# Vector-engine waits around the shared `turned` transpose buffer in the per-tile pipeline

A Trainium2 kernel in raw Bass, reviewed for correctness before it was run.

## The reference

~~~python
import numpy as np
import jax
import jax.numpy as jnp
def _softmax(x, axis=-1):
    return jax.nn.softmax(x, axis=axis)
def _gelu(x):
    return jax.nn.gelu(x, approximate=True)
def _silu(x):
    return jax.nn.silu(x)
def _sigmoid(x):
    return jax.nn.sigmoid(x)
def _layernorm(x, axis=-1, eps=1e-05):
    m = jnp.mean(x, axis=axis, keepdims=True)
    v = jnp.var(x, axis=axis, keepdims=True)
    return (x - m) / jnp.sqrt(v + eps)
def _scatter_add(tgt, idx, src, axis=0):
    return tgt.at[idx].add(src)
def _segment_sum(src, seg, n):
    return jax.ops.segment_sum(src, seg, n)
kernel_name = 'mk_xattn_ffn_d1_seqx_r2_da9967'
def setup_inputs(seed: int=0):
    np.random.seed(seed)
    _w = jnp.asarray
    def _rec_inputs():
        import jax
        import jax.numpy as jnp
        _rk = jax.random.key(seed)
        x = 0.0002279 + 0.9999 * jax.random.normal(jax.random.fold_in(_rk, 1), (16, 1024, 512), jnp.float32)
        _lenS = 1024 - jax.random.randint(jax.random.fold_in(_rk, 7), (16,), 0, max(1, 1024 // 4) + 1, jnp.int32)
        _lenS2 = 64 - jax.random.randint(jax.random.fold_in(_rk, 8), (16,), 0, max(1, 64 // 4) + 1, jnp.int32)
        _ctx_1024P = jax.random.normal(jax.random.fold_in(_rk, 11), (16, 16, 512), jnp.float32)
        _ctx_1024c = jax.random.dirichlet(jax.random.fold_in(_rk, 511), 0.3 * jnp.ones((16,), jnp.float32), (16, 64))
        _ctx_1024t = jnp.einsum('bsk,bkd->bsd', _ctx_1024c, _ctx_1024P)
        _ctx_1024t = _ctx_1024t * jax.lax.rsqrt(jnp.mean(jnp.square(_ctx_1024t)) + 1e-12) * 0.953939
        ctx_1024 = -0.000392918 + 0.999932 * (_ctx_1024t + 0.3 * jax.random.normal(jax.random.fold_in(_rk, 611), (16, 64, 512), jnp.float32))
        fside_Bx16_0 = 0.119436 + 0.907674 * jax.random.normal(jax.random.fold_in(_rk, 12), (16, 16), jnp.float32)
        return (x, ctx_1024, fside_Bx16_0)
    x, ctx_1024, fside_Bx16_0 = _rec_inputs()
    def _L0_xattn_setup():
        import jax, jax.numpy as jnp
        import numpy as np
        DIM = 512
        HEADS = 16
        DIM_HEAD = 64
        INNER = HEADS * DIM_HEAD
        EPS = 1e-05
        def layernorm(x, w, b):
            mu = jnp.mean(x, axis=-1, keepdims=True)
            var = jnp.mean(jnp.square(x - mu), axis=-1, keepdims=True)
            return (x - mu) * jax.lax.rsqrt(var + EPS) * w + b
        key = jax.random.key(seed)
        ks = jax.random.split(key, 9)
        b, n1, n2 = (4, 2048, 128)
        x = jax.random.normal(ks[0], (b, n1, DIM), dtype=jnp.float32)
        latents = jax.random.normal(ks[1], (b, n2, DIM), dtype=jnp.float32)
        shift = jax.random.normal(ks[2], (b, HEADS), dtype=jnp.float32)
        scale = jax.random.normal(ks[3], (b, HEADS), dtype=jnp.float32)
        s = 1.0 / np.sqrt(DIM)
        Wq = jax.random.normal(ks[4], (DIM, INNER), dtype=jnp.float32) * s
        Wkv = jax.random.normal(ks[5], (DIM, 2 * INNER), dtype=jnp.float32) * s
        Wout = jax.random.normal(ks[6], (INNER, DIM), dtype=jnp.float32) * (1.0 / np.sqrt(INNER))
        ln1_w = jnp.ones((DIM,), jnp.float32)
        ln1_b = jnp.zeros((DIM,), jnp.float32)
        ln2_w = jnp.ones((DIM,), jnp.float32)
        ln2_b = jnp.zeros((DIM,), jnp.float32)
        return {'x': x, 'latents': latents, 'shift': shift, 'scale': scale, 'ln1_w': ln1_w, 'ln1_b': ln1_b, 'ln2_w': ln2_w, 'ln2_b': ln2_b, 'Wq': Wq, 'Wkv': Wkv, 'Wout': Wout}
    _L0_xattn_all = _L0_xattn_setup()
    _L0_xattn_in = {k: v for k, v in _L0_xattn_all.items() if k in ('ln1_w', 'ln1_b', 'ln2_w', 'ln2_b', 'Wq', 'Wkv', 'Wout')}
    del _L0_xattn_all
    def _L0_ffn_setup():
        import jax, jax.numpy as jnp
        import numpy as np
        D_MODEL = 512
        key = jax.random.key(seed)
        k_x, k_w, k_a1, k_a2 = jax.random.split(key, 4)
        x = jax.random.normal(k_x, (4, 1024, D_MODEL), dtype=jnp.float32)
        weight = jax.random.normal(k_w, (D_MODEL, D_MODEL), dtype=jnp.float32) * 0.02
        aux_weight1 = jax.random.normal(k_a1, (D_MODEL, D_MODEL), dtype=jnp.float32) * 0.02
        aux_weight2 = jax.random.normal(k_a2, (D_MODEL, D_MODEL), dtype=jnp.float32) * 0.02
        bias = jnp.zeros((D_MODEL,), dtype=jnp.float32)
        return {'x': x, 'weight': weight, 'aux_weight1': aux_weight1, 'aux_weight2': aux_weight2, 'bias': bias}
    _L0_ffn_all = _L0_ffn_setup()
    _L0_ffn_in = {k: v for k, v in _L0_ffn_all.items() if k in ('weight', 'aux_weight1', 'aux_weight2', 'bias')}
    del _L0_ffn_all
    return {'x': x, 'ctx_1024': ctx_1024, 'fside_Bx16_0': fside_Bx16_0, 'L0_xattn_ln1_w': _L0_xattn_in['ln1_w'], 'L0_xattn_ln1_b': _L0_xattn_in['ln1_b'], 'L0_xattn_ln2_w': _L0_xattn_in['ln2_w'], 'L0_xattn_ln2_b': _L0_xattn_in['ln2_b'], 'L0_xattn_Wq': _L0_xattn_in['Wq'], 'L0_xattn_Wkv': _L0_xattn_in['Wkv'], 'L0_xattn_Wout': _L0_xattn_in['Wout'], 'L0_ffn_weight': _L0_ffn_in['weight'], 'L0_ffn_aux_weight1': _L0_ffn_in['aux_weight1'], 'L0_ffn_aux_weight2': _L0_ffn_in['aux_weight2'], 'L0_ffn_bias': _L0_ffn_in['bias']}
def reference(x, ctx_1024, fside_Bx16_0, L0_xattn_ln1_w, L0_xattn_ln1_b, L0_xattn_ln2_w, L0_xattn_ln2_b, L0_xattn_Wq, L0_xattn_Wkv, L0_xattn_Wout, L0_ffn_weight, L0_ffn_aux_weight1, L0_ffn_aux_weight2, L0_ffn_bias):
    import jax
    import jax.numpy as jnp
    def _L0_xattn_ref(x, latents, shift, scale, ln1_w, ln1_b, ln2_w, ln2_b, Wq, Wkv, Wout):
        import jax, jax.numpy as jnp
        import numpy as np
        DIM = 512
        HEADS = 16
        DIM_HEAD = 64
        INNER = HEADS * DIM_HEAD
        EPS = 1e-05
        def layernorm(x, w, b):
            mu = jnp.mean(x, axis=-1, keepdims=True)
            var = jnp.mean(jnp.square(x - mu), axis=-1, keepdims=True)
            return (x - mu) * jax.lax.rsqrt(var + EPS) * w + b
        b = x.shape[0]
        xn = layernorm(x, ln1_w, ln1_b)
        ln = layernorm(latents, ln2_w, ln2_b)
        q = ln @ Wq
        kv = xn @ Wkv
        k, v = jnp.split(kv, 2, axis=-1)
        q = q.reshape(b, -1, HEADS, DIM_HEAD)
        k = k.reshape(b, -1, HEADS, DIM_HEAD)
        v = v.reshape(b, -1, HEADS, DIM_HEAD)
        q = q * (1.0 + scale[:, None, :, None]) + shift[:, None, :, None]
        attn_scale = DIM_HEAD ** (-0.5)
        qk = jnp.einsum('bihd,bjhd->bhij', q.astype(jnp.float32), k.astype(jnp.float32)) * attn_scale
        attn = jax.nn.softmax(qk, axis=-1).astype(v.dtype)
        out = jnp.einsum('bhij,bjhd->bihd', attn, v)
        out = out.reshape(b, -1, INNER)
        return out @ Wout
    def _L0_ffn_ref(x, weight, aux_weight1, aux_weight2, bias):
        import jax, jax.numpy as jnp
        import numpy as np
        D_MODEL = 512
        h = jnp.einsum('btc,cd->btd', x, weight)
        h = jnp.einsum('btc,cd->btd', h, aux_weight1)
        h = jnp.einsum('btc,cd->btd', h, aux_weight2)
        return jnp.tanh(h + bias)
    x = x + _L0_xattn_ref(ctx_1024, _layernorm(x, axis=-1), fside_Bx16_0, fside_Bx16_0, L0_xattn_ln1_w, L0_xattn_ln1_b, L0_xattn_ln2_w, L0_xattn_ln2_b, L0_xattn_Wq, L0_xattn_Wkv, L0_xattn_Wout)
    x = x + _L0_ffn_ref(_layernorm(x, axis=-1), L0_ffn_weight, L0_ffn_aux_weight1, L0_ffn_aux_weight2, L0_ffn_bias)
    return x
_drawn_inputs = setup_inputs
def setup_inputs(seed=0):
    import zlib
    import numpy as np
    out = dict(_drawn_inputs(seed))
    spreads = {'L0_xattn_ln1_w': (1.0, 0.2),
     'L0_xattn_ln1_b': (0.0, 0.1),
     'L0_xattn_ln2_w': (1.0, 0.2),
     'L0_xattn_ln2_b': (0.0, 0.1),
     'L0_ffn_bias': (0.0, 0.1)}
    factors = {}
    for name, (base, spread) in spreads.items():
        noise = np.random.default_rng([zlib.crc32(name.encode()), seed]).standard_normal(out[name].shape)
        drawn = base * np.exp(spread * noise) if base else spread * noise
        out[name] = jnp.asarray(drawn.astype(out[name].dtype))
    for name, factor in factors.items():
        out[name] = (out[name] * factor).astype(out[name].dtype)
    return out
~~~

## The kernel before

This version failed with a data race:

~~~text
RaceCondition: Single-core race (core 0)
WRITE(turned) without proper synchronization with prior op READ(turned) which is DVE instruction #184, but this WRITE is only synchronized with DVE instructions through #182.
Prior Instruction I-4256 : DVE TensorTensor wait:S[s_pTh1]>=2 out=[dt.float32r@pT_lo_set+512:[[1024, 128], [1, 512]]] in=[dt.float32@turned_set:[[512, 128], [1, 512]], dt.float32@pT_hi_set+512:[[1024, 128], [1, 512]]] op=AluOpType.subtract  update:S[s_pTl1]++1
Current Instruction I-4270 : DVE StreamTranspose wait:S[s_x2Tl]>=R[DVE_tmp_4262] out=[dt.float32@turned_set:[[512, 128], [1, 512]]] in=[dt.float32@x2_moved_set:[[512, 128], [32, 4], [128, 4], [1, 32]]]  update:S[s_x2t]++1
~~~

Parts that the change does not touch are left out, as marked.

~~~python
from contextlib import ExitStack
import numpy as np
import concourse.bass as bass
from concourse import mybir
F32 = mybir.dt.float32
F32R = mybir.dt.float32r
ALU = mybir.AluOpType
ACT = mybir.ActivationFunctionType
AX_XY = mybir.AxisListType.XY
P = 128
BANK = 512
EPS = 1e-5
B, ROWS, D = 16, 1024, 512
CTX, H, DH = 64, 16, 64
INNER = H * DH
PAIRS = H // 2
DC = D // P
TPB = ROWS // P
T = B * TPB
RING = 8
SCALE = DH ** -0.5
assert DH == CTX == P // 2 and D == BANK and INNER == 2 * BANK and TPB == 8 == RING
def build(nc, x, x_turned, ctx_rows, fs_cols, ln1_w, ln1_b, ln2_w, ln2_b, wqT, wkv, wout, ffn_wT, aux1T, aux2,
          ffn_bias, ident_in, out):
    p_scratch = nc.dram_tensor("p_scratch", (2, P, INNER), F32, kind="Internal").ap()
    x2_scratch = nc.dram_tensor("x2_scratch", (2, P, D), F32, kind="Internal").ap()
    kv_scratch = nc.dram_tensor("kv_scratch", (2, PAIRS, P, B, CTX), F32, kind="Internal").ap()
# ... lines 28 to 30 left out
    with ExitStack() as ctx:
        def sb(name, cols, dt=F32):
            return ctx.enter_context(nc.sbuf_tensor(name, [P, cols], dt))
        def sem(name):
            return ctx.enter_context(nc.semaphore(name))
# ... lines 36 to 44 left out
        with nc.sbuf_tensor("stage_more", [P, 4 * D], F32) as stage_more:
# ... lines 46 to 76 left out
        S = [take(INNER) for _ in range(2)]
# ... lines 78 to 84 left out
        banks = [ctx.enter_context(nc.psum_tensor(f"bank{i}", [P, BANK], F32)) for i in range(8)]
# ... lines 86 to 88 left out
        bias_ps = (O_ps, spare_ps)
        def at_least(eng, s, n):
            if not isinstance(n, int) or n > 0:
                eng.wait_ge(s, n)
# ... lines 93 to 103 left out
        RING_W = 5
# ... lines 105 to 108 left out
        WQ, WO = pairs_of(wqT), pairs_of(wout)
# ... lines 110 to 114 left out
        WV_FIRST = len(chunks)
        chunks += [(wk_v[1, k], M_hi, M_lo, k * 1024, "w3") for k in range(4)]
        WQ_FIRST = len(chunks)
        chunks += [(WQ[g], Wq_hi, Wq_lo, g * 1024, "w3") for g in range(4)]
        chunks += [(WO[g], Wo_hi, Wo_lo, g * 1024, "k") for g in range(4)]
        CHUNKS = len(chunks)
        turn_bank, prod_ps = banks[0:4], banks[4:8]
        CTX_TILES = B * CTX // P
# ... lines 123 to 138 left out
        for n in range(4 * PAIRS):
            pe_steps += [("kv", n)] + ([("turn", 4 + n // 2)] if n in (1, 3, 5, 7) else [])
            steps += [("kv", n)] + beside.get(n, [])
        kv_where = lambda n: ((n // 8) % 2, n // 16, n % 8)
# ... lines 143 to 145 left out
        CENTERED = {c: n for n, c in enumerate((4, 5, *range(WQ_FIRST, WQ_FIRST + 4)))}
# ... lines 147 to 154 left out
        def evacuated(step, i):
            if step == "turn":
                cut = lambda y: y.rearrange("p (k r) -> p k r", k=DC)
                return [cut(y[:, :])[:, :, i * P:(i + 1) * P] for y in (N_hi, N_lo)] + [cut(turn_bank[i % 4][:])]
            hi, lo, col = (Wq_hi, Wq_lo, 2048) if step == "a12" else (W3_hi, W3_lo, 0)
            return [y[:, col + i * D:col + (i + 1) * D] for y in (hi, lo)] + [prod_ps[i][:]]
        sems_of = {"a12": s_a12, "w3": s_w3, "turn": s_turn}
        ctx_t = ctx_rows.rearrange("(n p) d -> n p d", p=P)
        def setup_sp(sp):
            def load_chunk(c):
                at_least(sp, s_slo, c - RING_W + 1)
                dst, src = stage[c % RING_W], chunks[c][0]
                if len(src.shape) == 3:
# ... lines 168 to 183 left out
            for step, i in steps:
                if step == "split" and i + RING_W < CHUNKS:
                    load_chunk(i + RING_W)
                if step == "load":
                    sp.wait_ge(s_turn[0], i - 2)
                    load_ctx(i)
                if step == "split" and i == 0:
                    load_ctx(2)
                if step == "w3" and i == 0:
                    load_row(ln2_w, ln2_w_row, s_rows)
                    load_row(ln2_b, ln2_b_row, s_rows)
# ... lines 195 to 216 left out
        def setup_pool(pool):
# ... lines 218 to 221 left out
            for step, i in steps:
                if step == "stats":
                    pool.wait_ge(s_cv, i + 1)
                    at_least(pool, s_cz, i)
                    pool.tensor_tensor(rs1[:], var1[:], minus_half[:], ALU.pow).then_inc(s_crs, 1)
                if step == "norm":
# ... lines 228 to 246 left out
        def setup_act(act):
            for step, i in steps:
                if step == "split":
                    _, hi, _, col, gate = chunks[i]
                    if i in CENTERED:
                        act.wait_ge(s_wc, CENTERED[i] + 1)
                    else:
                        act.wait_ge(s_stage[i % RING_W], 16 * (i // RING_W + 1))
                    if gate == "w3":
# ... lines 256 to 264 left out
                if step == "kv":
                    act.wait_ge(s_kv, i + 1)
                    at_least(act, s_kvst[i % 2], 16 * (i // 2))
                    act.copy(kv_out[i % 2], prod_ps[i % 4][:]).then_inc(s_kvo, 1)
                if step == "k0":
# ... lines 270 to 273 left out
        def setup_dve(dve):
# ... lines 275 to 280 left out
            for step, i in steps:
                if step == "stats":
                    at_least(dve, s_cz, i)
                    dve.wait_ge(s_ctx[i % 3], 16 * (i // 3 + 1))
                    dve.bn_stats(bn1, ctx_in[i % 3]).then_inc(s_cbn, 1)
# ... lines 286 to 304 left out
                if step == "fold":
# ... lines 306 to 311 left out
                    for k in range(2):
                        at_least(dve, s_bq, 2 * i + k)
                        dve.scalar_tensor_tensor(out=ctx_in[2], in0=src[:, k * D:(k + 1) * D], scalar=1.0,
                                                 in1=ln2_b_row, op0=ALU.mult, op1=ALU.mult,
# ... lines 316 to 319 left out
                if step == "center":
                    dve.wait_ge(s_stage[i % RING_W], 16 * (i // RING_W + 1))
                    if i >= WQ_FIRST:
                        dve.wait_ge(s_fold, i - WQ_FIRST + 1)
                    at_least(dve, s_wc, CENTERED[i] - 1)
                    for k in range(2):
                        n = 2 * CENTERED[i] + k
                        at_least(dve, s_wag, n)
                        dve.bn_stats(bn_w, stage[i % RING_W][:, k * D:(k + 1) * D]).then_inc(s_wbn, 1)
                        dve.wait_ge(s_wbn, n + 1)
# ... lines 330 to 341 left out
        def setup_pe(pe):
            for step, i in pe_steps:
# ... lines 344 to 366 left out
                if step == "turn":
                    if i == 0:
                        pe.wait_ge(s_ident, 16)
                    at_least(pe, s_turn[2], i - 3)
                    pe.wait_ge(s_czb, i + 1)
                    for k in range(DC):
                        tr = pe.transpose(turn_bank[i % 4][:, k * P:(k + 1) * P], ctx_in[i % 3][:, k * P:(k + 1) * P], ident)
                    tr.then_inc(s_turn[0], 1)
                if step == "kv":
# ... lines 376 to 382 left out
                    if i < 4:
                        pe.wait_ge(s_w3[2], i + 1)
                    else:
                        pe.wait_ge(s_kvo, i - 3)
                    w = (M_hi, M_lo) if which else (Wo_hi, Wo_lo)
                    st = lambda y, k: y[:, k * INNER + p * P:k * INNER + (p + 1) * P]
                    mo = lambda y, k: y[:, k * 1024 + half * BANK:k * 1024 + (half + 1) * BANK]
# ... lines 390 to 399 left out
        s_xTh, s_xTl = sem("s_xTh"), sem("s_xTl")
        s_x2Th, s_x2Tl = sem("s_x2Th"), sem("s_x2Tl")
        s_sc, s_sb, s_mx, s_sub, s_ex = two("s_sc"), two("s_sb"), two("s_mx"), two("s_sub"), two("s_ex")
        s_sum, s_inv, s_p = two("s_sum"), two("s_inv"), two("s_p")
        s_pw, s_pr = two("s_pw"), two("s_pr")
        s_pt, s_pTh, s_pTl = two("s_pt"), two("s_pTh"), two("s_pTl")
        s_o, s_x2, s_f, s_fb, s_th, s_y = (sem(n) for n in ("s_o", "s_x2", "s_f", "s_fb", "s_th", "s_y"))
        s_m, s_mh, s_mr, s_mq, s_mlg, s_mlv = (sem(n) for n in ("s_m", "s_mh", "s_mr", "s_mq", "s_mlg", "s_mlv"))
# ... lines 408 to 425 left out
        def load_x(sp, u, r):
            at_least(sp, s_xout[r], 2 * (u - r) if not isinstance(u, int) else 16 * (u // RING))
            sp.dma_start(xr[r], x_t[bass.ds(u, 1), :, :].rearrange("o p d -> (o p) d")).then_inc(s_xin[r], 16)
        def load_xT(sp, u, r):
            at_least(sp, s_xTl, u - 1)
            sp.dma_start(xT[r], xT_t[bass.ds(u, 1), :, :].rearrange("o p c -> (o p) c")).then_inc(s_xT[r], 16)
        def x_loaded(eng, u, r):
# ... lines 433 to 436 left out
        def load_k(sp, b):
            at_least(sp, s_vp, b)
            load_kv(sp, 0, b, s_kin)
        def load_v(sp, b):
# ... lines 441 to 456 left out
        def k_prepare_act(act, b):
            at_least(act, s_bi[1], b)
            act.wait_ge(s_ku, b + 1)
            act.copy(ku_hi[:], kus).then_inc(s_kuh, 1)
            at_least(act, s_n, 8 * b)
            act.wait_ge(s_ks, b + 1)
            for half in range(2):
# ... lines 464 to 479 left out
        def m_bank_read(pe, b8, c):
            if c % 2:
                pe.wait_ge(s_mlv, b8 + c // 2 + 1)
            else:
                pe.wait_ge(s_mr, 2 * b8 + c + 1)
                pe.wait_ge(s_mq, b8 + c // 2 + 1)
        def fold_m_pe(pe, b8, cs, free=lambda c: None):
            for c in cs:
                if c == 0:
                    pe.wait_ge(s_kp, b8 // 8 + 1)
                if c < 4:
                    free(c)
                else:
                    m_bank_read(pe, b8, c - 4)
                dc, g = m_where(c)
# ... lines 495 to 515 left out
        def m_dve(dve, b8, cs):
            for c in cs:
                k = c // 2
                rest = in_pairs((m_rest_v if c % 2 else m_rest_g)[k % 2])
                if c == 1:
                    dve.wait_ge(s_kul, b8 // 8 + 1)
                if k >= 2:
                    dve.wait_ge(s_mlv if c % 2 else s_mlg, b8 + k - 1)
                dve.wait_ge(s_mh, 2 * b8 + c + 1)
                dve.tensor_tensor(rest, m_ps(c, 0), m_part(M_hi, c, F32), ALU.subtract).then_inc(s_mr, 1)
# ... lines 526 to 534 left out
        def fold_n_pe(pe, b8, ps, free):
            pe.wait_ge(s_vp, b8 // 8 + 1)
            for p in ps:
                if p < 4:
                    free(p)
                else:
                    pe.wait_ge(s_nl, b8 + p - 3)
                mo = lambda y: y[:, p * D:(p + 1) * D]
# ... lines 543 to 561 left out
        def layernorm_stats(act, src, st, var, eps, s_sum, s_mean, s_sq, s_var, s_rs, u, mul):
            act.activation(junk_ps[:], src, ACT.Identity, accum_out=st[:, 0:1]).then_inc(s_sum, 1)
            act.wait_ge(s_sum, u + 1)
            act.activation(st[:, 1:2], st[:, 0:1], ACT.Identity, scale=-1.0 / D).then_inc(s_mean, 1)
            act.wait_ge(s_mean, u + 1)
            act.activation(junk_ps[:], src, ACT.Square, bias=st[:, 1:2], accum_out=st[:, 2:3]).then_inc(s_sq, 1)
            act.wait_ge(s_sq, u + 1)
            at_least(act, s_rs, u)
            act.activation(var[:], st[:, 2:3], ACT.Identity, bias=eps[:], scale=mul / D).then_inc(s_var, 1)
        def ln1_stats(act, u, r):
            x_loaded(act, u, r)
            layernorm_stats(act, xr[r], st1, var1, eps1, s_xsum1, s_mean1, s_sq1, s_var1, s_rs1, u, 1.0 + EPS)
        def pow1(pool, u):
            pool.wait_ge(s_var1, u + 1)
            at_least(pool, s_sb[1], u)
            pool.tensor_tensor(rs1[:], var1[:], minus_half[:], ALU.pow).then_inc(s_rs1, 1)
        def xT_split_hi(act, u, r):
            act.wait_ge(s_xT[r], 8 * (u - r) + 16)
            at_least(act, s_sc[1], u)
            act.copy(xT_hi[:], xT[r]).then_inc(s_xTh, 1)
        def xT_split_lo(eng, u, r):
            eng.wait_ge(s_xTh, u + 1)
            at_least(eng, s_sc[1], u)
            eng.tensor_tensor(xT_lo[:], xT[r], xT_hi[:].bitcast(F32), ALU.subtract).then_inc(s_xTl, 1)
        def parts(t, m):
            known = isinstance(t, int)
            return dict(scores=not known or t < T, following=not known or t + 1 < T,
                        attn=not known or 1 <= t <= T, x2=not known or 2 <= t <= T + 1, ffn=not known or t >= 3,
                        fold_m=m == 7 and (not known or t + 1 < T), fold_n=m == 0 and (not known or t < T),
                        more=not known or t + TPB < T)
        def ended(t, m):
            return not isinstance(t, int) or t >= 3
        def slot_sp(sp, t, m):
            has = parts(t, m)
            fetch = not isinstance(t, int) or t + 2 < T
            if has["x2"]:
                sp.wait_ge(s_x2, t - 1)
                sp.dma_start(x2_scratch[m % 2], xr[(m - 2) % RING]).then_inc(s_x2w, 16)
            if fetch:
                load_xT(sp, t + 2, m % 2)
            if has["more"] and m == 3:
                load_k(sp, (t + 5) // 8)
            if has["more"] and m == 5:
                load_v(sp, (t + 3) // 8)
            if has["x2"]:
                sp.wait_ge(s_x2w, 16 * (t - 1))
                for a in range(4):
                    src = x2_scratch[m % 2].rearrange("(g r) (a c) -> a r g c", g=4, a=4)[a]
                    dst = x2_moved[a * J2:(a + 1) * J2, :].rearrange("p (g c) -> p g c", g=4)
                    sp.dma_start(dst, src).then_inc(s_x2r, 16)
            if has["scores"]:
                for q in range(2):
                    sp.wait_ge(s_p[q], t + 1)
                    sp.dma_start(p_scratch[m % 2][:, q * BANK:(q + 1) * BANK], half_of(S[m % 2], q)).then_inc(s_pw[q], 16)
                for q in range(2):
                    sp.wait_ge(s_pw[q], 16 * t + 16)
                    at_least(sp, s_pt[q], t)
                    for a in range(4):
                        src = p_scratch[m % 2].rearrange("(g r) (q a c) -> q a r g c", g=4, q=2, a=4)[q, a]
                        dst = half_of(p_moved, q)[a * J2:(a + 1) * J2, :].rearrange("p (g c) -> p g c", g=4)
                        sp.dma_start(dst, src).then_inc(s_pr[q], 16)
            if has["ffn"]:
                sp.wait_ge(s_y, t - 2)
                r = (m - 3) % RING
                sp.dma_start(out_t[bass.ds(t - 3, 1), :, :].rearrange("o p d -> (o p) d"), xr[r]).then_inc(s_xout[r], 16)
            if fetch:
                load_x(sp, t + 2, (m + 2) % RING)
        def slot_pe(pe, t, m):
            has = parts(t, m)
            first = isinstance(t, int) and t == 0
            if has["scores"]:
                pe.wait_ge(s_xTh, t + 1)
                for q in range(2):
                    if m == 0:
                        pe.wait_ge(s_mlg, t + 4 * q + 4)
                        pe.wait_ge(s_mlv, t + 4 * q + 4)
                        m_bank_read(pe, t, 12 + q)
                    if m == 1:
                        pe.wait_ge(s_nl, t + 4 + q)
                    at_least(pe, s_sb[q], t)
                    mo = lambda y, k: y[:, k * INNER + q * BANK:k * INNER + (q + 1) * BANK]
                    st = lambda y, k: y[:, k * P:(k + 1) * P]
                    passes(pe, S_ps[q][:], [(st(xT_hi, k), st(xT_lo, k), mo(M_hi, k), mo(M_lo, k)) for k in range(DC)],
                           (lambda: pe.wait_ge(s_xTl, t + 1)) if q == 0 else None).then_inc(s_sc[q], 1)
            def chain():
                pe.wait_ge(s_x2Th, t - 2)
                at_least(pe, s_fb, t - 3)
                st = lambda y, k: y[:, k * P:(k + 1) * P]
                mo = lambda y, k: y[:, k * D:(k + 1) * D]
                def before_lo():
                    if has["fold_m"]:
                        fold_m_pe(pe, t + 1, (0, 1), lambda c: pe.wait_ge(s_sb[c], t + 1))
                    pe.wait_ge(s_x2Tl, t - 2)
                passes(pe, F_ps[:], [(st(x2T_hi, k), st(x2T_lo, k), mo(W3_hi, k), mo(W3_lo, k)) for k in range(DC)],
                       before_lo).then_inc(s_f, 1)
            if has["fold_m"]:
                pe.wait_ge(s_x2, t - 1)
                bias_pe(pe, t + 1)
            if has["ffn"]:
                chain()
            if has["attn"]:
                at_least(pe, s_x2, t - 1)
                if m == 1:
                    pe.wait_ge(s_nl, t + 7)
            if first:
                fold_n_pe(pe, t, range(4), lambda c: pe.wait_ge(s_sb[c], t + 1) if c < 2 else None)
            folds = ((2, 3, 4), (5, 6, 7), (8, 9, 10, 11), (12, 13, 14, 15))
            for q in range(2):
                ks = range(4 * q, 4 * q + 4)
                if has["fold_m"]:
                    fold_m_pe(pe, t + 1, folds[2 * q])
                    if q == 0:
                        pe.wait_ge(s_bs, (t + 1) // 8 + 1)
                if has["attn"]:
                    pe.wait_ge(s_pTh[q], t)
                    for k in ks:
                        for mv in (N_hi, N_lo):
                            pe.matmul(O_ps[:], pT_hi[:, k * P:(k + 1) * P], n_cols(mv, k),
                                      start=(k == 0 and mv is N_hi), stop=False)
                if has["fold_m"]:
                    fold_m_pe(pe, t + 1, folds[2 * q + 1])
                if has["attn"]:
                    pe.wait_ge(s_pTl[q], t)
                    for k in ks:
                        mm = pe.matmul(O_ps[:], pT_lo[:, k * P:(k + 1) * P], n_cols(N_hi, k), start=False, stop=(k == 7))
                    if q == 1:
                        mm.then_inc(s_o, 1)
            if has["fold_n"]:
                fold_n_pe(pe, t, range(4 * first, 8), lambda c: pe.wait_ge(s_sb[c], t + 1) if c < 2 else None)
        def slot_act(act, t, m):
            has = parts(t, m)
            first = isinstance(t, int) and t == 0
            def exp(q):
                act.wait_ge(s_sub[q], t + 1)
                s = half_of(S[m % 2], q)
                act.activation(s, s, ACT.Exp).then_inc(s_ex[q], 1)
            def pT_hi_part(q):
                at_least(act, s_o, t - 1)
                act.wait_ge(s_pt[q], t)
                act.copy(half_of(pT_hi, q), turned[:]).then_inc(s_pTh[q], 1)
            if has["ffn"]:
                act.wait_ge(s_x2t, t - 2)
                at_least(act, s_f, t - 3)
                act.copy(x2T_hi[:], turned[:]).then_inc(s_x2Th, 1)
            if has["x2"]:
                act.wait_ge(s_x2, t - 1)
                layernorm_stats(act, xr[(m - 2) % RING], st2, var2, eps2, s_xsum2, s_mean2, s_sq2, s_var2, s_rs2, t - 2, 1.0)
            if has["scores"]:
                exp(0)
            if has["attn"]:
                pT_hi_part(0)
            if has["following"]:
                xT_split_hi(act, t + 1, (m + 1) % 2)
                ln1_stats(act, t + 1, (m + 1) % RING)
            if first:
                fold_hi(act, t, range(6), s_n, s_nh, N_fold[2])
            if has["scores"]:
                exp(1)
            if has["fold_m"]:
                m_act(act, t + 1, range(2))
                bias_copy(act, t + 1)
            if has["attn"]:
                pT_hi_part(1)
            if has["fold_n"] and not first:
                v_prepare_act(act, t // 8)
            if has["more"] and m == 4:
                k_prepare_act(act, (t + 4) // 8)
            if has["fold_m"]:
                m_act(act, t + 1, range(2, 10))
            if ended(t, m):
                act.wait_ge(s_fb, t - 2)
                act.activation(hid, hid, ACT.Tanh).then_inc(s_th, 1)
            if has["fold_m"]:
                m_act(act, t + 1, range(10, 16))
            if has["fold_n"]:
                fold_hi(act, t, range(6 * first, 8), s_n, s_nh, N_fold[2])
        def slot_dve(dve, t, m):
            has = parts(t, m)
            first = isinstance(t, int) and t == 0
            r2 = (m - 2) % RING
            def read_scores(q):
                dve.wait_ge(s_sc[q], t + 1)
                if m == 0 and q == 0:
                    dve.wait_ge(s_bs, t // 8 + 1)
                    dve.wait_ge(s_mlg, t + 8)
                dve.wait_ge(s_rs1, t + 1)
                dve.scalar_tensor_tensor(out=half_of(S[m % 2], q), in0=S_ps[q][:], scalar=rs1[:, 0:1],
                                         in1=half_of(bias, q), op0=ALU.mult, op1=ALU.add).then_inc(s_sb[q], 1)
            def maximum(q):
                dve.wait_ge(s_sb[q], t + 1)
                dve.tensor_reduce(row_max[m % 2][:, q * H2:(q + 1) * H2], heads(half_of(S[m % 2], q)), AX_XY,
                                  ALU.max).then_inc(s_mx[q], 1)
            def inverse_sums(q):
                hs = slice(q * H2, (q + 1) * H2)
                dve.wait_ge(s_ex[q], t + 1)
                dve.tensor_reduce(row_sum[m % 2][:, hs], heads(half_of(S[m % 2], q)), AX_XY, ALU.add).then_inc(s_sum[q], 1)
                dve.wait_ge(s_sum[q], t + 1)
                sums = row_sum[m % 2][:, hs].rearrange("p (h k) -> p h k", h=2).unsqueeze(2).to_broadcast([P, 2, 2, 4])
                dve.reciprocal(row_inv[m % 2][:, q * H:(q + 1) * H].rearrange("p (h s k) -> p h s k", h=2, s=2),
                               sums).then_inc(s_inv[q], 1)
            def turn_p(q):
                dve.wait_ge(s_pr[q], 64 * t)
                blocks = half_of(p_moved, q).rearrange("p (g k j) -> p k g j", g=4, j=J2)
                dve.transpose(turned[:].rearrange("p (k g r) -> p k g r", k=4, g=4), blocks).then_inc(s_pt[q], 1)
            def pT_lo_part(q):
                at_least(dve, s_o, t - 1)
                dve.wait_ge(s_pTh[q], t)
                dve.tensor_tensor(half_of(pT_lo, q), turned[:], half_of(pT_hi, q).bitcast(F32),
                                  ALU.subtract).then_inc(s_pTl[q], 1)
            if has["ffn"]:
                dve.wait_ge(s_x2r, 64 * (t - 2))
                at_least(dve, s_x2Tl, t - 3)
                blocks = x2_moved[:].rearrange("p (g k j) -> p k g j", g=4, j=J2)
                dve.transpose(turned[:].rearrange("p (k g r) -> p k g r", k=4, g=4), blocks).then_inc(s_x2t, 1)
            if has["x2"]:
                dve.wait_ge(s_o, t - 1)
                dve.tensor_tensor(xr[r2], O_ps[:], xr[r2], ALU.add).then_inc(s_x2, 1)
            if has["scores"]:
                read_scores(0)
            if has["ffn"]:
                dve.wait_ge(s_x2Th, t - 2)
                at_least(dve, s_f, t - 3)
                dve.tensor_tensor(x2T_lo[:], turned[:], x2T_hi[:].bitcast(F32), ALU.subtract).then_inc(s_x2Tl, 1)
            if has["scores"]:
                maximum(0)
            if has["attn"]:
                turn_p(0)
            if has["scores"]:
                read_scores(1)
            if first:
                fold_lo(dve, t, range(2), *N_fold)
            if has["scores"]:
                maximum(1)
            if first:
                fold_lo(dve, t, range(2, 8), *N_fold)
            if has["attn"]:
                pT_lo_part(0)
            if has["scores"]:
                inverse_sums(0)
            if has["fold_m"]:
                m_dve(dve, t + 1, range(2))
            if has["attn"]:
                turn_p(1)
            if ended(t, m):
                dve.wait_ge(s_f, t - 2)
                at_least(dve, s_y, t - 3)
                dve.wait_ge(s_rs2, t - 2)
                dve.scalar_tensor_tensor(out=hid, in0=F_ps[:], scalar=rs2[:, 0:1], in1=ffn_bias_row[:],
                                         op0=ALU.mult, op1=ALU.add).then_inc(s_fb, 1)
            if has["scores"]:
                inverse_sums(1)
            if has["fold_m"]:
                m_dve(dve, t + 1, range(2, 4))
            if has["attn"]:
                pT_lo_part(1)
            if has["fold_m"]:
                m_dve(dve, t + 1, range(4, 6))
            if has["fold_n"] and not first:
                diag_lo(dve, s_vh, s_vp, t // 8)
            if has["more"] and m == 4:
                diag_lo(dve, s_kh, s_kp, (t + 4) // 8)
            if has["fold_m"]:
                m_dve(dve, t + 1, range(6, 16))
            if has["fold_n"] and not first:
                fold_lo(dve, t, range(8), *N_fold)
        def slot_pool(pool, t, m):
            has = parts(t, m)
            def subtract_maximum(q):
                pool.wait_ge(s_mx[q], t + 1)
                for h in range(2):
                    s = half_of(S[m % 2], q)[:, h * 256:(h + 1) * 256].rearrange("p (s k j) -> p s k j", s=2, j=J2)
                    row = row_max[m % 2][:, q * H2 + 4 * h:q * H2 + 4 * h + 4].unsqueeze(1).unsqueeze(3)
                    last = pool.tensor_tensor(s, s, row.to_broadcast([P, 2, 4, J2]), ALU.subtract)
                last.then_inc(s_sub[q], 1)
            def normalise(q):
                pool.wait_ge(s_inv[q], t + 1)
                s = half_of(S[m % 2], q).rearrange("p (c j) -> p c j", j=J2)
                inv = row_inv[m % 2][:, q * H:(q + 1) * H].unsqueeze(2).to_broadcast([P, H, J2])
                pool.tensor_tensor(s, s, inv, ALU.mult).then_inc(s_p[q], 1)
            if has["scores"]:
                subtract_maximum(0)
                subtract_maximum(1)
                normalise(0)
            if has["fold_m"]:
                m_pool(pool, t + 1, range(1))
            if has["scores"]:
                normalise(1)
            if has["fold_m"]:
                m_pool(pool, t + 1, range(1, 3))
            if has["following"]:
                xT_split_lo(pool, t + 1, (m + 1) % 2)
                pow1(pool, t + 1)
            if has["x2"]:
                pool.wait_ge(s_var2, t - 1)
                at_least(pool, s_fb, t - 2)
                pool.tensor_tensor(rs2[:], var2[:], minus_half[:], ALU.pow).then_inc(s_rs2, 1)
            if has["fold_m"]:
                m_pool(pool, t + 1, range(3, 5))
            if ended(t, m):
                pool.wait_ge(s_th, t - 2)
                pool.tensor_tensor(xr[(m - 3) % RING], xr[(m - 3) % RING], hid, ALU.add).then_inc(s_y, 1)
            if has["fold_m"]:
                m_pool(pool, t + 1, range(5, 8))
            if has["more"] and m == 3:
                k_prepare_pool(pool, (t + 5) // 8)
            if has["more"] and m == 4:
                ku_split_lo(pool, (t + 4) // 8)
        def run(eng, slot):
            for t in range(3):
                slot(eng, t, t)
            with eng.Fori(0, B - 1) as b:
                for j in range(3, TPB + 3):
                    slot(eng, b * TPB + j, j % TPB)
            for t in range(T - 5, T + 3):
                slot(eng, t, t % TPB)
        with nc.Block() as block:
            @block.sync
            def _(sp):
                setup_sp(sp)
                run(sp, slot_sp)
                for r in range(RING):
                    sp.wait_ge(s_xout[r], 16 * (T // RING))
            @block.tensor
            def _(pe):
                setup_pe(pe)
                pe.wait_ge(s_slo, CHUNKS)
                fold_m_pe(pe, 0, range(16))
                pe.wait_ge(s_kvo, 4 * PAIRS)
                bias_pe(pe, 0)
                run(pe, slot_pe)
            @block.scalar
            def _(act):
                setup_act(act)
                m_act(act, 0, range(8))
                xT_split_hi(act, 0, 0)
                m_act(act, 0, range(8, 16))
                bias_copy(act, 0)
                v_prepare_act(act, 0)
                run(act, slot_act)
            @block.vector
            def _(dve):
                setup_dve(dve)
                m_dve(dve, 0, range(16))
                xT_split_lo(dve, 0, 0)
                diag_lo(dve, s_vh, s_vp, 0)
                run(dve, slot_dve)
            @block.gpsimd
            def _(pool):
                setup_pool(pool)
                m_pool(pool, 0, range(8))
                run(pool, slot_pool)
def kernel(x, ctx_1024, fside_Bx16_0, L0_xattn_ln1_w, L0_xattn_ln1_b, L0_xattn_ln2_w, L0_xattn_ln2_b,
           L0_xattn_Wq, L0_xattn_Wkv, L0_xattn_Wout, L0_ffn_weight, L0_ffn_aux_weight1, L0_ffn_aux_weight2,
           L0_ffn_bias):
    import concourse.bacc as bacc
    from concourse.bass_utils import run_bass_kernel_spmd
    fs_cols = np.ascontiguousarray(
        np.repeat(np.asarray(fside_Bx16_0).reshape(B, PAIRS, 2).transpose(2, 0, 1).reshape(2, 1, B * PAIRS), P // 2, axis=1)
        .reshape(P, B * PAIRS))
    arrays = {
        "x": np.ascontiguousarray(x),
        "x_turned": np.ascontiguousarray(np.asarray(x).reshape(T, P, DC, P).transpose(0, 3, 2, 1).reshape(T, P, D)),
        "ctx_rows": np.ascontiguousarray(np.asarray(ctx_1024).reshape(B * CTX, D)),
        "fs_cols": fs_cols,
        "ln1_w": np.ascontiguousarray(L0_xattn_ln1_w), "ln1_b": np.ascontiguousarray(L0_xattn_ln1_b),
        "ln2_w": np.ascontiguousarray(L0_xattn_ln2_w), "ln2_b": np.ascontiguousarray(L0_xattn_ln2_b),
        "wqT": np.ascontiguousarray(np.asarray(L0_xattn_Wq).T),
        "wkv": np.ascontiguousarray(L0_xattn_Wkv), "wout": np.ascontiguousarray(L0_xattn_Wout),
        "ffn_wT": np.ascontiguousarray(np.asarray(L0_ffn_weight).T.reshape(D, 4, DC, P // 4).transpose(0, 2, 1, 3).reshape(D, D)),
        "aux1T": np.ascontiguousarray(np.asarray(L0_ffn_aux_weight1).T),
        "aux2": np.ascontiguousarray(L0_ffn_aux_weight2),
        "ffn_bias": np.ascontiguousarray(L0_ffn_bias),
        "ident_in": np.eye(P, dtype=np.float32),
    }
    nc = bacc.Bacc("TRN2", target_bir_lowering=False, num_devices=1, dynamic_dma_scratch_size=1024)
    args = [nc.dram_tensor(f"{name}_dram", a.shape, mybir.dt.from_np(a.dtype), kind="ExternalInput").ap()
            for name, a in arrays.items()]
    out = nc.dram_tensor("y_dram", (B, ROWS, D), F32, kind="ExternalOutput").ap()
    build(nc, *args, out)
    r = run_bass_kernel_spmd(nc, [{f"{name}_dram": a for name, a in arrays.items()}], core_ids=[0])
    return r.results[0]["y_dram"]
~~~

## The change

The three transposes of a slot (the residual tile `x2`, then the two halves of the softmax output) share one SBUF buffer, `turned`. Each is split into a high part by ScalarE and a low part by VectorE before the next transpose overwrites it. The change makes every transpose wait for the low-part subtraction that read the buffer just before it. The chain is x2 low part, first half, second half, then the next slot's x2 transpose, carried by `s_x2Tl`, `s_pTl[0]` and `s_pTl[1]`.

~~~diff
--- before.py
+++ after.py
@@ -760,8 +760,14 @@
                 dve.reciprocal(row_inv[m % 2][:, q * H:(q + 1) * H].rearrange("p (h s k) -> p h s k", h=2, s=2),
                                sums).then_inc(s_inv[q], 1)
             def turn_p(q):
                 dve.wait_ge(s_pr[q], 64 * t)
+                if q == 0 and has["ffn"]:
+                    dve.wait_ge(s_x2Tl, t - 2)
+                elif q == 0:
+                    at_least(dve, s_pTl[1], t - 1)
+                else:
+                    dve.wait_ge(s_pTl[0], t)
                 blocks = half_of(p_moved, q).rearrange("p (g k j) -> p k g j", g=4, j=J2)
                 dve.transpose(turned[:].rearrange("p (k g r) -> p k g r", k=4, g=4), blocks).then_inc(s_pt[q], 1)
             def pT_lo_part(q):
                 at_least(dve, s_o, t - 1)
@@ -769,9 +775,9 @@
                 dve.tensor_tensor(half_of(pT_lo, q), turned[:], half_of(pT_hi, q).bitcast(F32),
                                   ALU.subtract).then_inc(s_pTl[q], 1)
             if has["ffn"]:
                 dve.wait_ge(s_x2r, 64 * (t - 2))
-                at_least(dve, s_x2Tl, t - 3)
+                at_least(dve, s_pTl[1], t - 1)
                 blocks = x2_moved[:].rearrange("p (g k j) -> p k g j", g=4, j=J2)
                 dve.transpose(turned[:].rearrange("p (k g r) -> p k g r", k=4, g=4), blocks).then_inc(s_x2t, 1)
             if has["x2"]:
                 dve.wait_ge(s_o, t - 1)
~~~

## The check

The check is the build for the chip, then a run in the instruction-level simulator with its race detector on. The run must end, and the outputs must be finite and agree with the reference within bounds. The ways it can end:

A. it passes
B. a data race: two accesses to the same memory (SBUF, PSUM or DRAM) that nothing orders, a PSUM bank conflict among them
C. a semaphore race: a wait that different increments can meet, or an increment or clear that is not ordered with a wait and can change what the wait sees
D. deadlock or hang: instructions wait on each other for ever, whether the build finds the cycle, the simulator stops, or the run times out
E. NaN or inf turns up in an output or on the way
F. wrong values: finite, but they differ from the reference by more than the check allows
G. a read of memory that was never written or still holds another tile's data, or an access out of bounds
H. the build refuses the kernel: no space, an operand or instruction that the hardware rules do not allow, or a check of the builder such as low-precision accumulation
I. the chip stops the program with an error

## The review, before the run

**Who uses `turned`.** Slot t on VectorE runs the x2 transpose, `x2T_lo`, `turn_p(0)`, `pT_lo_part(0)`, `turn_p(1)` and `pT_lo_part(1)`. ScalarE also reads the buffer in the `x2T_hi` copy and in `pT_hi_part(q)`. Both sets of readers must finish before the next transpose.

**ScalarE readers: safe.** Each low-part subtraction first waits for `s_x2Th` or `s_pTh[q]`. A wait on the low part's semaphore therefore covers the ScalarE copy too.

**VectorE readers in steady state: safe.** Program order alone is not enough, as the race reported on the version before shows.
- `turn_p(0)` waits `s_x2Tl >= t - 2`. The first x2 low part is at t = 3, so slot t brings the count to t - 2.
- `turn_p(1)` waits `s_pTl[0] >= t`. Attention starts at t = 1, so the count is t.
- The x2 transpose waits `s_pTl[1] >= t - 1`, which slot t - 1 supplies. At t = 3 this is 2, the increment on the instruction named in the old race.
- At t = 1 and 2, `at_least(dve, s_pTl[1], t - 1)` gives 0 (skipped) and 1.

**Tail slots.** T = 16 * 8 = 128. The loop covers t = 3 to 14 * 8 + 10 = 122, and `for t in range(T - 5, T + 3)` covers 123 to 130. The stages end at different slots:
- `attn=not known or 1 <= t <= T` is true for t = 1..128. `pT_lo_part(1)`, the only visible place that increments `s_pTl[1]`, runs 128 times.
- `ffn=not known or t >= 3` is true through t = 130.

The x2 transpose is under `has["ffn"]` and now issues `at_least(dve, s_pTl[1], t - 1)`:
- t = 128 asks for 127: met.
- t = 129 asks for 128: met by slot 128.
- t = 130 asks for 129: the semaphore stops at 128.

`at_least` omits a wait only for n <= 0, so the wait for 129 is emitted. VectorE blocks in the last slot. ScalarE then waits on `s_x2t >= 128`, TensorE on `s_x2Th >= 128`, GpSimd on `s_th >= 128`, and SP on `s_y >= 128`. All of these depend on the blocked transpose. No other engine increments `s_pTl[1]` in the code shown.

The removed line, `at_least(dve, s_x2Tl, t - 3)`, asked for 127 at t = 130, which slot 129 supplies. It also named the correct previous reader there, because slot 129 has no attention. The new wait needs a bound of T, plus the old wait for slots that follow one without attention.

**Other buffers.**
- `x2_moved`: SP rewrites it after `s_x2 >= t - 1`; that add follows slot t's transpose on VectorE. Safe.
- `x2_scratch`: the same wait covers the reads counted by `s_x2r >= 64 * (t - 2)`. Safe.
- `p_moved`: SP waits `s_pt[q] >= t`. Safe.
- `pT_hi`, `pT_lo`: guarded by `s_o >= t - 1`. `x2T_hi`, `x2T_lo`: guarded by `s_f >= t - 3`. Safe.
- `hid` and `F_ps`: ordered by `s_f`, `s_fb`, `s_th` and `s_y`. Safe.
- `rs2`: x2 runs at t = 2..129, giving 128 increments; slot 130 asks for 128. Safe.
- `s_x2r`: 128 * 64 increments; slot 130 asks for 64 * 128. Met.

**Layouts and numerics.** Access patterns, dtypes and arithmetic are unchanged. The edit adds no buffer and no PSUM use.

**Remaining doubt.** The earlier run stopped at t = 3, so the folds at m = 7 and m = 0 in steady state were not exercised. Parts of them are not shown. A race there would be reported before slot 130.

**Least trusted place:** `at_least(dve, s_pTl[1], t - 1)` in front of the x2 transpose, at t = T + 2.

A 3%, B 7%, C 1%, D 86%, E 0.5%, F 1%, G 0.5%, H 0.7%, I 0.3%

Forecast: D.

## The result

The version deadlocked.

~~~text
DeadlockException: Deadlock detected!
simulate(): machine quiescent with 7 timeline(s) still parked — deadlock:
  core 0 I-2817: parked on SemWait { wait: SyncWait { sync_type: semaphore, id: 176, ant_name: Some("s_x2Th"), wait_mode: sem_ge_imm, wait_value: Some(128), wait_reg: None }, receive_overhead_ns: 12 }
  core 0 I-3842: parked on SemWait { wait: SyncWait { sync_type: semaphore, id: 171, ant_name: Some("s_x2t"), wait_mode: sem_ge_imm, wait_value: Some(128), wait_reg: None }, receive_overhead_ns: 4 }
  core 0 I-5028: parked on SemWait { wait: SyncWait { sync_type: semaphore, id: 203, ant_name: Some("s_pTl1"), wait_mode: sem_ge_imm, wait_value: Some(129), wait_reg: None }, receive_overhead_ns: 7 }
  core 0 I-5030: parked on DeviceAcquire { device: Engine { engine: DVE, component: WAIT_STAGE }, role: OTHER, parts: DeviceParts { mask: 65535, mode: 0 } }
  core 0 I-5574: parked on SemWait { wait: SyncWait { sync_type: semaphore, id: 208, ant_name: Some("s_th"), wait_mode: sem_ge_imm, wait_value: Some(128), wait_reg: None }, receive_overhead_ns: 35 }
  core 0 I-5579: parked on DeviceAcquire { device: Engine { engine: Pool, component: WAIT_STAGE }, role: OTHER, parts: DeviceParts { mask: 65535, mode: 0 } }
  core 0 I-778: parked on SemWait { wait: SyncWait { sync_type: semaphore, id: 209, ant_name: Some("s_y"), wait_mode: sem_ge_imm, wait_value: Some(128), wait_reg: None }, receive_overhead_ns: 0 }
  The program has branches, so an instruction said to be still to come may never run.
  Core 0: DVE is stuck at I-5028 (StreamTranspose, kernel.py:781): s_pTl1 (Sem203) is 128 and must be >= 129. Everything found on this core that adds to it has run; DVE I-5013 (TensorTensor, kernel.py:775) is the last in program order.
  Core 0: SP is stuck at I-778 (DMACopy, kernel.py:626): s_y (Sem209) is 127 and must be >= 128. PL I-5574 (TensorTensor, kernel.py:868) would add 1, but PL is stuck at it.
  Core 0: PL is stuck at I-5574 (TensorTensor, kernel.py:868): s_th (Sem208) is 127 and must be >= 128. ACT I-3845 (Activation, kernel.py:733) would add 1, but comes 2 instructions after I-3842, where ACT is stuck.
  Core 0: PE is stuck at I-2817 (EventSemaphore, just before kernel.py:97): s_x2Th (Sem176) is 127 and must be >= 128. ACT I-3843 (TensorCopy, kernel.py:705) would add 1, but comes 1 instruction after I-3842, where ACT is stuck.
  Core 0: ACT is stuck at I-3842 (EventSemaphore, just before kernel.py:705): s_x2t (Sem171) is 127 and must be >= 128. DVE I-5028 (StreamTranspose, kernel.py:781) would add 1, but DVE is stuck at it.
~~~

## The repair

A later version passed the same check. Against the failing version:

~~~diff
--- before.py
+++ after.py
@@ -770,19 +770,19 @@
                 blocks = half_of(p_moved, q).rearrange("p (g k j) -> p k g j", g=4, j=J2)
                 dve.transpose(turned[:].rearrange("p (k g r) -> p k g r", k=4, g=4), blocks).then_inc(s_pt[q], 1)
             def pT_lo_part(q):
                 at_least(dve, s_o, t - 1)
                 dve.wait_ge(s_pTh[q], t)
                 dve.tensor_tensor(half_of(pT_lo, q), turned[:], half_of(pT_hi, q).bitcast(F32),
                                   ALU.subtract).then_inc(s_pTl[q], 1)
             if has["ffn"]:
                 dve.wait_ge(s_x2r, 64 * (t - 2))
-                at_least(dve, s_pTl[1], t - 1)
+                at_least(dve, s_pTl[1], min(t - 1, T) if isinstance(t, int) else t - 1)
                 blocks = x2_moved[:].rearrange("p (g k j) -> p k g j", g=4, j=J2)
                 dve.transpose(turned[:].rearrange("p (k g r) -> p k g r", k=4, g=4), blocks).then_inc(s_x2t, 1)
             if has["x2"]:
                 dve.wait_ge(s_o, t - 1)
                 dve.tensor_tensor(xr[r2], O_ps[:], xr[r2], ALU.add).then_inc(s_x2, 1)
             if has["scores"]:
                 read_scores(0)
             if has["ffn"]:
                 dve.wait_ge(s_x2Th, t - 2)
~~~

## Why

**The line at fault.** The change put this wait in front of the x2 transpose, under `if has["ffn"]:`:

`at_least(dve, s_pTl[1], t - 1)`

It assumes that every slot with an x2 transpose follows a slot that raised `s_pTl[1]`. The last slot breaks that assumption.

**The counts.**
- T = B * TPB = 16 * 8 = 128.
- `attn=not known or 1 <= t <= T` holds for t = 1 to 128. Each of those slots runs `pT_lo_part(1)` once, so `s_pTl[1]` ends at 128.
- `ffn=not known or t >= 3` has no upper bound. The last loop, `for t in range(T - 5, T + 3)`, ends at t = 130.
- The wait asks for 127 at t = 128, 128 at t = 129 and 129 at t = 130.
- `at_least` drops a wait only when the number is not above zero, so the wait for 129 is emitted.

The tool message agrees: "s_pTl1 (Sem203) is 128 and must be >= 129. Everything found on this core that adds to it has run". The value 129 is t - 1 only at t = 130, so I-5028 is the transpose of the last slot. In VectorE's code order the last increment, I-5013, stands before I-5028. No cycle is needed: the waiter waits for an increment that does not exist.

**The other engines.** They are held through their own slot 130.
- ScalarE stops at I-3842 on `s_x2t` >= 128, which I-5028 would raise. Its copy I-3843 and its Tanh come later in its order.
- TensorE waits for `s_x2Th` >= 128, which I-3843 would raise.
- GpSimd's I-5574 waits for `s_th` >= 128, which I-3845 on ScalarE would raise.
- SP's I-778 waits for `s_y` >= 128, which I-5574 would raise.

The two remaining parked entries, I-5030 and I-5579, wait for the wait stages of DVE and Pool.

**The repair.** One line changes: the count becomes `min(t - 1, T) if isinstance(t, int) else t - 1`. At t = 130 it asks for 128, which slot 128 supplied. For every smaller t the number is unchanged. The `isinstance` branch keeps the plain expression inside the loop. There t comes from a register and reaches at most 14 * 8 + 10 = 122, so no bound is needed.

**Cure or silence.** At t = 130 the bounded wait no longer orders the transpose after its latest reader. That reader is the `x2T_lo` subtraction of slot 129, which has no attention. The order comes from another path:
- In slot 129 TensorE's `chain()` has `pe.wait_ge(s_x2Tl, t - 2)`, that is 127. Slot 129's subtraction raises that count.
- `chain()` then raises `s_f` to 127.
- VectorE passes `dve.wait_ge(s_f, t - 2)` later in slot 129, before it reaches slot 130.

The repaired version passed with the race detector on, so the repair is a cure. The waits in `turn_p` play no part in the hang, because `turn_p` runs only under `has["attn"]`.

**Not settled.** The body of `passes` is left out, so it is inferred that `before_lo` runs ahead of the matmul that raises `s_f`. No run tests each new wait in `turn_p` alone; the earlier race named only the reader that raises `s_pTl1`. Restoring the old `s_x2Tl` wait at t = 130 is not run.

## On a chip

On a chip VectorE would block at the same wait and the execute would end in a timeout, because the code contains no 129th increment of `s_pTl[1]`. The Trainium skill's page "Debugging Trainium Hangs" lists unsatisfiable semaphore waits as a usual cause of kernel-level hangs. This rests on the code and that page; no chip run is shown.

## The review in hindsight

The review was right in letter and cause. The deciding step was to count both sides at the drain: `pT_lo_part(1)` "runs 128 times" against "t = 130 asks for 129". Its list of the engines that would stall, with waits for 128 on `s_x2t`, `s_x2Th`, `s_th` and `s_y`, matches the tool's report.

There is one real flaw, in the proposed repair: "The new wait needs a bound of T, plus the old wait for slots that follow one without attention." The bound alone passed. The step assumed, without looking for an indirect path, that nothing else orders slot 130's transpose after slot 129's `x2T_lo`. The code shows such a path: `pe.wait_ge(s_x2Tl, t - 2)` in `chain()`, then the increment of `s_f`, then `dve.wait_ge(s_f, t - 2)` on VectorE in slot 129.

## What to carry to other kernels

When a wait in a software pipeline is moved to another stage's semaphore, compare the slot ranges of the waiting stage and the incrementing stage, and compute the wait at the last drain slot. If the producer stops earlier, bound the count by its total number of increments. Then check what orders the buffer in the drain slots, where the bounded wait no longer names the latest reader; an existing chain through another engine may already do so, and if nothing does, a further wait is needed.
